# A change to a kernel

A Trainium2 kernel in raw Bass. Each change is traced through the code before it is run; then its result is given, and at the end why.

## The inputs

The reference program's inputs, by name, type and shape:

~~~text
L0_attn_x: float32 [8, 1024, 256]
L0_attn_W_kv: float32 [256, 64]
L0_attn_g_kv: float32 [64]
L0_attn_W_kdec: float32 [64, 256]
L0_attn_W_vdec: float32 [64, 256]
L0_attn_W_q: float32 [256, 128]
L0_attn_W_qdec: float32 [128, 256]
L0_attn_W_krope: float32 [256, 512]
L0_attn_W_qrope: float32 [128, 512]
L0_attn_W_o: float32 [256, 256]
L0_ffn_Wm: float32 [256, 256]
L0_ffn_bm: float32 [256]
L0_ffn_expert_emb: float32 [32, 16]
L0_ffn_W1: float32 [16, 32, 128]
L0_ffn_b1: float32 [16, 128]
L0_ffn_W2: float32 [16, 128, 32]
L0_ffn_b2: float32 [16, 32]
L0_ffn_Wo: float32 [256, 256]
L0_ffn_bo: float32 [256]
L0_c: float32 [8, 256]
L0_wmod: float32 [256, 1536]
~~~

## The kernel

This version passes the check below. Parts that the changes do not touch are left out, as marked.

~~~python
from contextlib import ExitStack
import numpy as np
import concourse.bass as bass
from concourse import mybir
F32 = mybir.dt.float32
F32R = mybir.dt.float32r
BF16 = mybir.dt.bfloat16
ALU = mybir.AluOpType
ACT = mybir.ActivationFunctionType
AX = mybir.AxisListType
P = 128
B, T, C = 8, 1024, 256
NT = T // P
CH = C // P
NH, HD, RD = 16, 16, 32
QD = HD + RD
KVR, QR = 64, 128
HG = 4
# ... lines 19 to 22 left out
VW = 32
# ... lines 24 to 26 left out
FH, FD, NE, FI = 8, 32, 16, 128
XS = 3 * FD + 2
EPS_RMS, EPS_LN = 1e-6, 1e-5
HALF = 512
# ... lines 31 to 39 left out
def build(nc, dram):
    L = Names()
    L.x = dram["x"]
    L.w_kv = dram["w_kv"]
    L.g_kv = dram["g_kv"]
    L.w_kdec = dram["w_kdec"]
    L.w_vdec = dram["w_vdec"]
    L.w_q = dram["w_q"]
    L.w_qdec = dram["w_qdec"]
    L.w_krope = dram["w_krope"]
    L.w_qrope = dram["w_qrope"]
    L.w_o = dram["w_o"]
    L.wm = dram["wm"]
    L.bm = dram["bm"]
    L.emb = dram["emb"]
    L.w1 = dram["w1"]
    L.b1 = dram["b1"]
    L.w2 = dram["w2"]
    L.b2 = dram["b2"]
    L.wo = dram["wo"]
    L.bo = dram["bo"]
    L.cvec = dram["cvec"]
    L.wmod = dram["wmod"]
    L.cos_t = dram["cos_t"]
    L.sin_t = dram["sin_t"]
    L.out = dram["out"]
# ... lines 66 to 70 left out
    with root:
        L.mod_dram = nc.dram_tensor("mod_rows", [B, 6, C], F32, kind="Internal").ap()
        L.gt_dram = nc.dram_tensor("gate_rows", [FH * NE, T], F32, kind="Internal").ap()
        L.ident = sb("ident", [P, P])
        L.maskd = sb("maskd", [P, HALF])
        L.halves = sb("halves", [P, 2])
        L.wqs = sb("wqs", [P, CH, QR])
        L.wkvs = sb("wkvs", [P, CH, KVR])
        L.wkr = sb("wkr", [P, CH, NH * RD])
        L.wqr = sb("wqr", [QR, NH * RD])
        L.wqc = sb("wqc", [QR, NH * HD])
        L.wkvd = sb("wkvd", [P, 2, C])
        L.neg1 = sb("neg1", [1, P])
        L.ones = sb("ones", [2, P])
        L.gkv = sb("gkv", [P, 1])
        L.wos = sb("wos", [P, CH, C])
        L.wms = sb("wms", [P, CH, C])
        L.wfs = sb("wfs", [P, CH, C])
        L.embd = sb("embd", [P, 4 * NE])
        L.w1s = sb("w1s", [XS, NE, FI], F32R)
        L.w2s = sb("w2s", [P, NE, FD])
        L.b2c = sb("b2c", [P, NE])
        L.bmc = sb("bmc", [P, CH])
        L.bor = sb("bor", [P, C])
        L.cos = sb("cos", [P, T])
        L.sin = sb("sin", [P, T])
        L.rank = sb("rank", [P, NE])
        L.mhalf = sb("mhalf", [P, NT])
        L.xs = sb("xs", [P, NT, C])
        L.gate = sb("gate", [P, 2, C])
        L.moda = sb("moda", [P, 2, CH])
        L.modc = sb("modc", [P, 2, CH])
        L.stat = sb("stat", [P, NT, 6])
        L.mv = sb("mv", [P, NT, 2])
        L.vare = sb("vare", [P, NT])
        L.rstd = sb("rstd", [P, NT])
        L.kvar = sb("kvar", [P, NT])
        L.kstd = sb("kstd", [P, NT])
        L.tiny = sb("tiny", [P, 2])
        L.tstat = sb("tstat", [P, 4, 6])
        L.tmv = sb("tmv", [P, 4, 2])
        L.tvar = sb("tvar", [P, 4])
        L.tstd = sb("tstd", [P, 4])
        L.ao = sb("ao", [P, NT, C])
        L.rs = sb("rs", [P, 2, 4, HG])
        L.ps = root.enter_context(nc.psum_tensor("ps", [P, 8, HALF], F32))
        def bank(n, k=1):
            return L.ps[:, n:n + k, :].rearrange("p b c -> p (b c)")
        L.s_w = sem("s_w")
        L.s_wd = sem("s_wd")
        L.s_ws = sem("s_ws")
        L.s_wm = sem("s_wm")
        L.s_c = sem("s_c")
        L.s_out = sem("s_out")
        L.s_cv = sem("s_cv")
        L.s_w0 = sem("s_w0")
        L.s_w1 = sem("s_w1")
        L.s_wl = sem("s_wl")
        L.s_ph = sem("s_ph")
        L.s_pk = sem("s_pk")
        L.s_pw = sem("s_pw")
        L.s_pm = sem("s_pm")
        L.s_pv = sem("s_pv")
        L.s_pp = sem("s_pp")
        L.s_pa = sem("s_pa")
        routing = ["st", "ad", "rs", "xn", "hi", "lo", "r", "e", "x2", "gd", "one"]
        L.names_a = ["a_x", "a_mod", "p_rt", "p_sh", "p_add", "p_ng", "p_c2", "p_c3", "p_mq2", "p_mk2", "p_mq3", "p_mk3", "c_s", "c_exp",
                     "c_sel", "c_pv", "c_o", "c_rp", "c_rd", "c_ra", "c_rs", "c_mf", "c_row20", "c_row30", "c_row11",
                     "c_row21", "c_row31", "d0_w", "d1_one"] + [f"d0_{x}" for x in routing]
        L.names_b = ["e_l1", "e_gelu", "e_l2", "e_gb0", "e_gb1", "e_gb2", "e_gb3", "e_gy", "e_add", "e_xb", "e_nx", "e_nm",
                     "e_nst", "e_nr", "e_nn", "f_p", "f_v", "f_a", "f_sq", "f_sh", "f_rt", "f_add", "f_ks", "f_mf", "f_mq0", "f_mk0", "f_mq1",
                     "f_mk1", "f_cq", "f_ck", "f_cc", "f_ng", "f_row00", "f_row01", "f_row10", "f_one"] \
            + [f"d1_{x}" for x in routing[:-1]]
        L.S = {n: sem(n) for n in L.names_a + L.names_b}
# ... lines 145 to 147 left out
        L.bank, L.clear = bank, clear
# ... lines 149 to 151 left out
        L.lay = lay
# ... lines 153 to 157 left out
class Regions:
# ... lines 159 to 177 left out
    def place(self, L):
        self.begin("front")
        L.va = self.take("front", NT, NH, VW)
        base = self.at["front"]
        L.ht = self.take("front", CH, T)
        L.qct = self.take("front", T)
        L.ck = self.take("front", 2, T)
        L.rc = self.take("front", 2, T)
        L.rt = self.take("front", 3, 2, HALF)
        L.mx0 = self.take("front", NG, 4 * HG)
        L.mx1 = self.take("front", NG, 4 * HG, 2)
        L.mxf = self.take("front", 4 * HG)
        L.mr = self.take("front", 4, P)[0:4 * HG]
        L.gm = self.take("front", 6, 4 * FH)
        self.begin("front", base)
        L.at = self.take("front", CH, HALF)
        L.xn2 = self.take("front", 4, C)
        L.h2t = self.take("front", CH, HALF)
        L.lg, L.ea, L.eb, L.ec = [self.take("front", 4 * FH, NE) for _ in range(4)]
        L.thi = self.take("front", CH, HALF).bitcast(F32R)
        L.tlo = self.take("front", CH, HALF).bitcast(F32R)
        L.t32 = self.take("front", CH, HALF)
# ... lines 200 to 202 left out
        qk = [self.take("heads", 2, T) for _ in range(2)] + [self.take("wide", 2, T) for _ in range(6)]
        L.q2, L.k2 = qk[0::2], qk[1::2]
        self.begin("wide")
        L.x2 = self.take("wide", 2, FH, HALF)[0:XS].bitcast(F32R)
        L.gb = self.take("wide", 4, 2, HALF)
        self.begin("rest")
        L.wfg = self.take("rest", CH, C)
        L.bog = self.take("rest", C)
        own = self.at["rest"]
        L.wog = self.take("rest", CH, C)
        shared = self.at["rest"]
        L.pt = self.take("rest", PTS, 2, HALF)
        L.ot = self.take("rest", 2, HALF)
        self.begin("rest", REST_WORDS - 2 * HALF)
        L.junk_a = [self.take("rest", HALF) for _ in range(2)]
        self.begin("rest", shared)
        L.hm = self.take("rest", 4, T)
        L.ct = self.take("rest", CH, T)
        L.gy = self.take("rest", 3, HALF)
        L.kvt = self.take("rest", HALF)
# ... lines 223 to 225 left out
        L.junk_b = [part, self.take("rest", HALF)]
# ... lines 227 to 234 left out
def load_shift(sp, L, n):
    md = L.mod_dram[n:n + 1]
    for j in range(2):
        for h in range(CH):
            sp.dma_start(L.moda[:, j, h:h + 1],
                         md[:, j, h * P:(h + 1) * P].rearrange("a (p o) -> (a p) o", o=1)).then_inc(L.S["e_nm"], 16)
# ... lines 241 to 244 left out
def norm_stats(v, L):
# ... lines 246 to 252 left out
    v.tensor_scalar(L.vare[:, :], L.mv[:, :, 1], EPS_LN, None, ALU.add).then_inc(S["e_nst"], 1)
# ... lines 254 to 268 left out
PAIRS = [masked_pairs(0), [(((i, 0, pr),),) for i in range(4, 8) for pr in range(2)]]
for k, pair in enumerate(masked_pairs(1)):
    PAIRS[1].insert(2 + 2 * k, pair)
ROWS = [(0, 0), (0, 1), (1, 0), (2, 0), (3, 0), (1, 1), (2, 1), (3, 1)]
def key_range(i, n):
# ... lines 274 to 281 stand in the diff
    def __init__(self, items, banks, filled, read, rope0, moved, junk, before, alone=False):
        self.banks, self.filled, self.read, self.rope0, self.moved, self.junk = banks, filled, read, rope0, moved, junk
        self.before, self.alone = before, alone
        self.start, self.end, self.frees, self.last_masked = {}, {}, [], {}
        done, masked = {"v": 0, "a": 0}, None
        for item in items:
            e = READER.get(item[0], "v")
            self.start[item] = len(self.frees)
            for _ in range(USES.get(item[0], 1)):
                done[e] += 1
                self.frees.append((read[e], done[e]))
            self.end[item] = (read[e], done[e])
            if item[0] == "pair" and item[2][0][1] == item[2][0][0] // 4:
                self.last_masked[item], masked = masked, item
    def last(self, bank):
        n = self.banks.index(bank)
        return self.frees[max(u for u in range(len(self.frees)) if u % len(self.banks) == n)]
    def wait(self, eng, L, item):
        name, count = self.end[item]
        eng.wait_ge(L.S[name], count)
def ring_write(pe, L, R, item, k=0):
    u = R.start[item] + k
    if u >= len(R.banks):
        name, count = R.frees[u - len(R.banks)]
        pe.wait_ge(L.S[name], count)
    elif R.banks[u] in R.before:
        name, count = R.before[R.banks[u]]
        pe.wait_ge(L.S[name], count)
    return L.bank(R.banks[u % len(R.banks)])
def ring_read(eng, L, R, item, k=0):
    u = R.start[item] + k
    eng.wait_ge(L.S[R.filled], u + 1)
    return L.bank(R.banks[u % len(R.banks)])
def item_matmuls(pe, L, R, item):
    S, kind = L.S, item[0]
    if kind in USES and not USES[kind]:
# ... lines 318 to 324 stand in the diff
        for i, n, pr in parts:
            keys = key_range(i, n)
            w = keys.stop - keys.start
            for hh in range(2):
                rows = slice(HP * hh, HP * hh + QD)
                mm = pe.matmul(outs[hh][:, at:at + w], L.q2[g][rows, pr, i * P:(i + 1) * P].bitcast(F32R),
                               L.k2[g][rows, pr, keys].bitcast(F32R), start=True, stop=True)
                if (i, n, pr) == parts[-1]:
                    mm.then_inc(S[R.filled], 1)
            at += w
        return
    if kind == "kc":
        R.wait(pe, L, ("std",))
        cols = slice(item[1] * P, (item[1] + 1) * P)
        outs = [ring_write(pe, L, R, item, c) for c in range(2)]
        for c in range(2):
            rows = slice(KVR * c, KVR * c + KVR)
            pe.matmul(outs[c], L.wkvd[rows, 0, cols], L.kvt[rows, :], start=True, stop=True).then_inc(S[R.filled], 1)
        return
    if kind == "v":
        R.wait(pe, L, ("std",))
        outs = [ring_write(pe, L, R, item, c) for c in range(2)]
        for t in range(2):
            tokens = slice((2 * item[1] + t) * P, (2 * item[1] + t + 1) * P)
            for c in range(2):
                rows = slice(KVR * c, KVR * c + KVR)
                mm = pe.matmul(outs[c][:, t * C:(t + 1) * C], L.kvt[rows, tokens], L.wkvd[rows, 1, :], start=True, stop=True)
                if t:
                    mm.then_inc(S[R.filled], 1)
        return
    out = ring_write(pe, L, R, item)
    if kind == "ht":
        c, j = item[1:]
        pe.wait_ge(S["e_nn"], 4 * c + 4)
        for t in range(4):
            mm = pe.transpose(out[:, t * P:(t + 1) * P], L.xn[:, 4 * c + t, j * P:(j + 1) * P], L.ident[:, :])
    elif kind == "qct":
        c = item[1]
        R.wait(pe, L, ("ht", c, CH - 1))
        for k in range(CH):
            mm = pe.matmul(out, L.wqs[:, k, :], L.ht[:, k, half(c)], start=(k == 0), stop=(k == CH - 1))
    elif kind == "kvt":
        R.wait(pe, L, ("ht", 1, CH - 1))
        for k in range(CH):
            for c in range(2):
# ... lines 370 to 376 stand in the diff
        if isk:
            for k in range(CH):
                mm = pe.matmul(out, L.wkr[:, k, hd], L.ht[:, k, half(c)], start=(k == 0), stop=(k == CH - 1))
        else:
            mm = pe.matmul(out, L.wqr[:, hd], L.qct[:, half(c)], start=True, stop=True)
    elif kind == "sum":
        R.wait(pe, L, ("kvt",))
        for t in range(4):
            mm = pe.matmul(out[:, 2 * t:2 * t + 2], L.kvsq[:, t * P:(t + 1) * P], L.halves[:, :], start=True, stop=True)
    elif kind == "qc":
        h, c = item[1:]
        R.wait(pe, L, ("qct", c))
        mm = pe.matmul(out, L.wqc[:, h * P:(h + 1) * P], L.qct[:, half(c)], start=True, stop=True)
    elif kind == "std":
        pe.wait_ge(S["f_ks"], 1)
        for t in range(4):
            for c in range(2):
                mm = pe.matmul(out[KVR * c:KVR * c + KVR, t * P:(t + 1) * P],
                               L.kstd[:, 4 * c + t:4 * c + t + 1].broadcast_to([P, KVR]), L.ident[:, :], start=True, stop=True)
    elif kind == "row":
# ... lines 397 to 399 left out
        else:
            R.wait(pe, L, ("pair", g, *PAIRS[0][-1]))
        mm = pe.transpose(out[0:4 * HG, 0:P], L.mxf if c else L.mx0[:, g, :], L.ident[:, :])
    elif kind == "sums":
        m = item[1]
        pe.wait_ge(S["c_o"], m + 1)
        for t in range(4):
            mm = pe.transpose(out[:, t * P:(t + 1) * P], L.ot[:, m % 2, t * P:(t + 1) * P], L.ident[:, :])
    elif kind == "tr":
        c, j = item[1:]
        R.wait(pe, L, ("sums", SEQ.index((NG - 1, c))))
        for t in range(4):
            mm = pe.transpose(out[:, t * P:(t + 1) * P], L.ao[:, 4 * c + t, j * P:(j + 1) * P], L.ident[:, :])
    elif kind == "o":
        c, n = item[1:]
        R.wait(pe, L, ("tr", c, CH - 1))
        if c == 0:
            pe.wait_ge(S["d0_w"], 5)
        for t in range(2):
            for k in range(CH):
                mm = pe.matmul(out[:, t * C:(t + 1) * C], L.at[:, k, (2 * n + t) * P:(2 * n + t + 1) * P], L.wog[:, k, :],
                               start=(k == 0), stop=(k == CH - 1))
    elif kind == "tr2":
        c, j = item[1:]
        pe.wait_ge(S[f"d{c}_xn"], 4)
        for t in range(4):
            mm = pe.transpose(out[:, t * P:(t + 1) * P], L.xn2[:, t, j * P:(j + 1) * P], L.ident[:, :])
    elif kind == "tm":
        c, j = item[1:]
        R.wait(pe, L, ("tr2", c, CH - 1))
        for k in range(CH):
            mm = pe.matmul(out, L.wms[:, k, j * P:(j + 1) * P], L.h2t[:, k, :], start=(k == 0), stop=(k == CH - 1))
    elif kind == "lg":
        c = item[1]
        R.wait(pe, L, ("tm", c, CH - 1))
        for t in range(4):
            for j in range(CH):
                o = t * P + j * 4 * NE
                mm = pe.matmul(out[:, o:o + 4 * NE], L.t32[:, j, t * P:(t + 1) * P], L.embd[:, :], start=True, stop=True)
    elif kind == "gt":
        c = item[1]
        pe.wait_ge(S[f"d{c}_r"], 17)
        for t in range(4):
            mm = pe.transpose(out[:, t * P:(t + 1) * P], L.eb[:, t * FH:(t + 1) * FH, :].rearrange("p a b -> p (a b)"),
                              L.ident[:, :])
    elif kind == "out":
        n = item[1]
        pe.wait_ge(S["e_add"], 30 * (n // 2 + 1))
        for t in range(2):
            for k in range(CH):
                mm = pe.matmul(out[:, t * C:(t + 1) * C], L.ct[:, k, (2 * n + t) * P:(2 * n + t + 1) * P], L.wfg[:, k, :],
                               start=(k == 0), stop=(k == CH - 1))
    mm.then_inc(S[R.filled], 1)
def item_vector(v, L, R, item):
# ... lines 454 to 457 left out
    if kind == "pair":
        g, parts = item[1:]
        for hh in range(2):
            src = ring_read(v, L, R, item, hh)
            at = 0
            for i, n, pr in parts:
                w = key_range(i, n).stop - n * HALF
                m = (2 * hh + pr) * 4 + i % 4
                dst = L.mx1[:, g, m, n:n + 1] if i // 4 else L.mx0[:, g, m:m + 1]
# ... lines 467 to 476 left out
    elif kind == "rmax":
        g = item[1]
        R.wait(v, L, ("pair", g, *PAIRS[1][-1]))
        v.tensor_reduce(L.mxf, L.mx1[:, g, :, :], AX.X, ALU.max).then_inc(S["c_mf"] if g else S["f_mf"], 1)
    elif kind == "row":
        g, c = item[1:]
        src = ring_read(v, L, R, item)
        v.tensor_copy(L.mr[:, ROWS.index((g, c)) % 4, :], src[0:4 * HG, 0:P]).then_inc(read, 1)
    elif kind == "sums":
# ... lines 486 to 493 left out
        dst = L.ao[:, 4 * c:4 * c + 4, g * HG * HD:(g + 1) * HG * HD]
        v.tensor_tensor(dst.rearrange("p t (h d) -> p t h d", d=HD), src[:, :, :, 0:HD],
                        L.rs[:, m % 2, :, :].unsqueeze(3).broadcast_to([P, 4, HG, HD]), ALU.mult).then_inc(read, 1)
    elif kind == "rope":
        r = item[1]
        n = r - R.rope0
        src = ring_read(v, L, R, item)
        if n >= 3:
            v.wait_ge(S["p_add"] if R.rope0 else S["f_add"], n - 2)
        v.stream_shuffle(L.rt[:, r % 3, 1, :], src, SWAP).then_inc(S["p_sh"] if R.rope0 else S["f_sh"], 1)
# ... lines 504 to 510 stand in the diff
                        ALU.add).then_inc(read, 1)
    elif kind == "kvt":
        src = ring_read(v, L, R, item)
        v.tensor_copy(L.kvt, src).then_inc(S["f_sq"], 1)
        v.wait_ge(S["f_sq"], 1)
        v.tensor_tensor(L.kvsq, src, L.kvt, ALU.mult).then_inc(read, 1)
    elif kind == "sum":
        src = ring_read(v, L, R, item)
        v.tensor_scalar(L.kvar[:, :].rearrange("p (c t) -> p t c", c=2), src[:, 0:NT].rearrange("p (t c) -> p t c", c=2), 1.0 / KVR, EPS_RMS, ALU.mult, ALU.add).then_inc(read, 1)
    elif kind == "std":
        src = ring_read(v, L, R, item)
        v.wait_ge(S["f_sq"], 1)
        v.tensor_tensor(L.kvt, src, L.kvt, ALU.mult).then_inc(read, 1)
    elif kind == "o":
# ... lines 525 to 529 left out
        v.tensor_tensor(rows, src, rows, ALU.add).then_inc(read, 1)
        R.wait(v, L, item)
        for t in range(2):
            v.bn_stats(L.tstat[:, 2 * n + t, :], L.xs[:, 4 * c + 2 * n + t, :]).then_inc(S[f"d{c}_st"], 1)
    elif kind == "stats":
# ... lines 535 to 539 left out
        v.tensor_scalar(L.tvar[:, :], L.tmv[:, :, 1], EPS_LN, None, ALU.add).then_inc(S[f"d{c}_st"], 1)
# ... lines 541 to 546 left out
    elif kind == "tr2":
# ... lines 548 to 551 left out
        v.tensor_scalar(L.h2t[:, j, :], src, L.modc[:, 1, j:j + 1], L.modc[:, 0, j:j + 1], ALU.mult,
                        ALU.add).then_inc(read, 1)
# ... lines 554 to 558 left out
    elif kind == "lg":
        src = ring_read(v, L, R, item)
        v.tensor_copy(L.lg.rearrange("p a b -> p (a b)"), src).then_inc(read, 1)
        R.wait(v, L, item)
# ... lines 563 to 567 left out
    elif kind == "out":
# ... lines 569 to 572 left out
        v.tensor_tensor(rows, src, rows, ALU.add).then_inc(read, 1)
def item_scalar(act, nc, L, R, item):
# ... lines 575 to 584 left out
    elif kind == "tm":
# ... lines 586 to 588 left out
        R.wait(act, L, item)
        nc.scalar.copy(L.thi[:, j, :], L.t32[:, j, :]).then_inc(S[f"d{c}_hi"], 1)
    elif kind == "qct":
        src = ring_read(act, L, R, item)
        nc.scalar.copy(L.qct[:, half(item[1])], src).then_inc(read, 1)
    elif kind == "qc":
# ... lines 595 to 597 left out
    elif kind == "kc":
# ... lines 599 to 603 left out
            src = ring_read(act, L, R, item, c).rearrange("p (t h d) -> p t h d", t=2, d=HD)
            for t in range(2):
                ins = nc.scalar.copy(L.va[:, 4 * c + 2 * item[1] + t, :, 0:HD], src[:, t, :, :])
            ins.then_inc(read, 1)
def item_pool(g, L, R, item):
# ... lines 609 to 615 stand in the diff
        g.wait_ge(turned, n + 1)
        R.wait(g, L, item)
# ... lines 618 to 623 stand in the diff
        g.tensor_tensor(L.rc[:, isk, half(c)], L.rt[:, r % 3, 0, :], L.rt[:, r % 3, 1, :], ALU.add).then_inc(added, 1)
    elif kind == "sum":
        R.wait(g, L, item)
        g.tensor_tensor(L.kstd[:, :], L.kvar[:, :], L.mhalf[:, :], ALU.pow).then_inc(S["f_ks"], 1)
# ... lines 628 to 637 left out
def move_rope(sp, L, g, k, done):
    dst = (L.q2, L.k2)[k][g]
    for h in range(HG):
        base = HP * (h % 2)
        sp.dma_start(dst[base:base + RD, h // 2, :], L.rc[RD * h:RD * h + RD, k, :]).then_inc(done, 16)
def move_content(sp, L, k, heads, done):
    dst, src = (L.q2, L.k2)[k], (L.cq, L.ck)[k]
    for head in heads:
        base, h = HP * (head % 2) + RD, head % 8
        sp.dma_start(dst[head // HG][base:base + HD, head % HG // 2, :],
                     src[HD * h:HD * h + HD, head // 8, :]).then_inc(done, 16)
# ... lines 649 to 654 left out
def move_neg(sp, L, g, done):
    for hh in range(2):
        sp.dma_start(L.k2[g][HP * hh + MROW:HP * hh + MROW + 1, :, :].rearrange("o h (t p) -> o (h t) p", p=P),
                     L.neg1[:, :].unsqueeze(1).broadcast_to([1, 2 * NT, P])).then_inc(done, 16)
# ... lines 659 to 667 left out
def move_gates(sp, L, R, c):
    R.wait(sp, L, ("gt", c))
    sp.dma_start(L.gt_dram[:, half(c)], L.gt[c]).then_inc(L.S[f"d{c}_gd"], 16)
def front_queries(sp, L, R):
    S = L.S
    move_neg(sp, L, 0, S["f_ng"])
    R.wait(sp, L, ("qc", 0, 1))
    move_content(sp, L, 0, range(HG), S["f_cq"])
    sp.wait_ge(S["f_add"], 2)
    move_rope(sp, L, 0, 0, S["f_mq0"])
def front_keys(sp, L, R):
    S = L.S
    R.wait(sp, L, ("kc", 0))
    move_content(sp, L, 1, range(HG), S["f_ck"])
    sp.wait_ge(S["f_add"], 4)
    move_rope(sp, L, 0, 1, S["f_mk0"])
def front_second(sp, L):
    S = L.S
    move_neg(sp, L, 1, S["f_ng"])
    for k in range(2):
        move_content(sp, L, k, range(HG, 2 * HG), S["f_cc"])
        sp.wait_ge(S["f_add"], 4 + 2 * k + 2)
        move_rope(sp, L, 1, k, S["f_m" + "qk"[k] + "1"])
def front_row(sp, L, R, g, c):
    R.wait(sp, L, ("row", g, c))
    move_row(sp, L, g, c, L.S[f"f_row{g}{c}"])
FRONT_MOVED = {0: [("f_mq0", 16 * HG), ("f_mk0", 16 * HG), ("f_cq", 16 * HG), ("f_ck", 16 * HG)],
               1: [("f_mq1", 16 * HG), ("f_mk1", 16 * HG), ("f_cc", 16 * 2 * HG)]}
def choose(v, L, c, k):
# ... lines 697 to 730 left out
    elif k == 13:
        ins = v.tensor_tensor(ea, ea, eb, ALU.add)
    elif k == 14:
        v.wait_ge(S[f"d{c}_e"], 1)
        ins = v.tensor_reduce(z, ec, AX.X, ALU.add)
# ... lines 736 to 742 left out
class Opening:
    def __init__(self, nc, e):
# ... lines 745 to 748 left out
        self.wmo = e.lay.view("rest", 1280, CH, 6 * C)
        self.ct = e.lay.view("rest", 4352, CH, B)
        self.cs = e.lay.view("rest", 4368, CH, B)
        self.m01 = e.lay.view("rest", 5376, 2 * C)[0:B]
        self.m25 = e.lay.view("rest", 8448, 4, C)[0:B]
        self.g1 = e.lay.view("rest", 0, 2, C)[0:B]
# ... lines 755 to 767 stand in the diff
            (e.wkvs[:, :, :], e.w_kv.rearrange("(k p) n -> p k n", p=P)),
            (e.wqr[:, :], e.w_qrope), (e.cos[:, :], e.cos_t), (e.sin[:, :], e.sin_t),
            (e.wqc[:, :], e.w_qdec), (e.wkr[:, :, :], e.w_krope.rearrange("(k p) n -> p k n", p=P)),
        ] + [(e.wkvd[KVR * k:KVR * k + KVR, n, :], w) for k in range(2) for n, w in enumerate((e.w_kdec, e.w_vdec))] \
            + [(e.gkv[KVR * k:KVR * k + KVR, :], e.g_kv.rearrange("(p o) -> p o", o=1)) for k in range(2)]
        w1t = self.w1t
        self.late = [
# ... lines 775 to 779 left out
            (e.w2s[:, :, :], e.w2.rearrange("e i o -> i e o")),
            (e.bmc[:, :], e.bm.rearrange("(k p) -> p k", p=P)),
            (e.bor[:, :], e.bo.partition_broadcast(P)),
        ] + [(e.b2c[FD * k:FD * k + FD, :], e.b2.rearrange("e o -> o e")) for k in range(4)]
# ... lines 784 to 805 stand in the diff
        g.memset(e.ident[:, :], 0.0).then_inc(e.s_c, 1)
        g.memset(e.maskd[:, :], 0.0).then_inc(e.s_c, 1)
        g.memset(e.mhalf[:, :], -0.5).then_inc(e.s_c, 1)
        g.memset(e.neg1[:, :], -1.0).then_inc(e.s_c, 1)
        g.memset(e.ones[:, :], 1.0).then_inc(e.s_c, 1)
        for k in range(NE):
            g.memset(e.rank[:, k:k + 1], float(NE - k)).then_inc(e.s_c, 1)
        g.wait_ge(e.s_c, 3)
        g.affine_select(out=e.ident[:, :], in_=e.ident[:, :], compare_op=ALU.not_equal, fill=1.0,
                        base=0, pattern=[[-1, P]], channel_multiplier=1).then_inc(e.s_c, 1)
        g.affine_select(out=e.maskd[:, HALF - P:], in_=e.maskd[:, HALF - P:], compare_op=ALU.is_ge, fill=NEG,
                        base=0, pattern=[[-1, P]], channel_multiplier=1).then_inc(e.s_c, 1)
        g.wait_ge(e.s_c, self.consts)
# ... lines 819 to 821 left out
        for item in self.items:
            item_pool(g, e, self.R, item)
        g.wait_ge(e.s_pw, 1)
        g.tensor_tensor(self.w1l, self.w1t, self.w1h.bitcast(F32), ALU.subtract).then_inc(e.s_pw, 1)
    def scalar(self, act):
# ... lines 827 to 842 stand in the diff
            act.dma_start(e.w1s[a:b, :, :].bitcast(F32), src[a:b, :, :].bitcast(F32)).then_inc(e.s_ws, 16)
    def tensor(self, pe):
        e, R = self.e, self.R
        def modulation(n):
            for k in range(CH):
                mm = pe.matmul(e.bank(n)[0:B, :], self.cs[:, k, :], self.wmo[:, k, n * HALF:(n + 1) * HALF],
                               start=(k == 0), stop=(k == CH - 1))
# ... lines 850 to 855 stand in the diff
            if item[0] in ("kvt", "rope"):
                pe.wait_ge(e.s_w, self.early_done)
            if item == ("sum",):
                pe.wait_ge(e.s_ph, 1)
# ... lines 860 to 868 stand in the diff
        modulation(2)
        for item in self.second[1:]:
            item_matmuls(pe, e, R, item)
    def vector(self, v):
        e, R = self.e, self.R
# ... lines 874 to 890 stand in the diff
        ga = m[:, 0::3, :]
        v.wait_ge(e.s_pm, 1)
        self.R.wait(v, e, self.second[-1])
        v.tensor_scalar(m[:, 2, :], m[:, 2, :], 1.0, None, ALU.add).then_inc(e.s_pm, 1)
# ... lines 895 to 901 left out
        v.scalar_tensor_tensor(out=ga, in0=g1, scalar=-1.0, in1=g2, op0=ALU.add, op1=ALU.mult).then_inc(e.s_pm, 1)
SEQ = [(0, 0), (1, 0), (0, 1), (2, 0), (3, 0), (1, 1), (2, 1), (3, 1)]
MAIN = [(g, c, j) for g, c in SEQ for j in range(4 * c + 4)]
NM = len(MAIN)
NU = 2 * 2 * NE * 2
NQ = NU // 2
AHEAD = 2
EARLY = 3
PLACES = [(1, 0), (2, 0), (3, 0), (5, 0), (7, 0)]
PLACES += [(s, part) for s in range(9, 37) for part in range(2 - s % 2)]
def attend_slots(img):
    slots = [([], [], []) for _ in range(NM)]
    if img:
        slots[1][1].extend([("out", 2), ("out", 3)])
        places = PLACES
        pairs = [("pair", 1, *p) for p in PAIRS[1][AHEAD:AHEAD + 5]]
        pairs += [("pair", g, *p) for g in (2, 3) for p in PAIRS[0]]
        pairs += [("pair", 1, *p) for p in PAIRS[1][AHEAD + 5:]]
        pairs += [("pair", g, *p) for g in (2, 3) for p in PAIRS[1]]
    else:
# ... lines 922 to 932 stand in the diff
    ropes = {s: ("rope", 8 + k) for k, s in enumerate((0, 2, 3, 4, 5, 6, 7, 8) if img else (3, 5, 6, 7, 8, 9, 10, 11))}
    for (s, part), pair in zip(places, pairs):
        if part and img and s and s in ropes:
            slots[s][1].append(ropes.pop(s))
        slots[s][part].append(pair)
    for s, rope in ropes.items():
        slots[s][1].append(rope)
    for s, g in ((21, 1), (29, 2), (37, 3)):
        slots[s][0].insert(0, ("rmax", g))
    for s, row in ((13, (2, 0)), (17, (3, 0)), (21, (1, 1)), (29, (2, 1)), (37, (3, 1))):
        slots[s][2].append(("row", *row))
    for m, gc in enumerate(SEQ[:-1]):
        last = max(s for s, step in enumerate(MAIN) if step[:2] == gc)
        slots[last + 2][2].append(("sums", m))
    slots[27][1].append(("tr", 0, 0))
    slots[28][1].append(("tr", 0, 1))
    slots[32][1].append(("o", 0, 0))
    slots[33][1].extend([("o", 0, 1), ("stats", 0)])
    slots[34][1].append(("xn", 0))
    slots[37][1].extend([("tr2", 0, 0), ("tr2", 0, 1)])
    slots[38][1].append(("tm", 0, 0))
    slots[39][1].extend([("tm", 0, 1), ("tlo", 0, 0)])
    slots[40][1].extend([("tlo", 0, 1), ("lg", 0), ("chain", 0, 1), ("chain", 0, 2)])
    slots[41][1].append(("exp", 0))
    for k in range(3, 18):
        slots[41 + (k - 3) // 3][1].append(("chain", 0, k))
    slots[46][2].append(("gt", 0))
    return slots
def expert_slots(img):
    slots = [[] for _ in range(NQ)]
# ... lines 963 to 994 left out
    at(25, ("kc", 1), ("rope", 4))
    at(26, ("rope", 5))
    at(27, ("rope", 6), ("rope", 7))
    wanted = [(0, p) for p in PAIRS[0] + PAIRS[1]] + [(1, p) for p in PAIRS[0] + PAIRS[1][:AHEAD]]
    steps = [28, 30, 32, 34, 35] + [37, 38, 39, 41, 42, 44, 45, 47, 48, 49, 50, 51, 52] + [53, 55, 57, 59, 60, 61, 62]
    for q, (g, p) in zip(steps, wanted):
        at(q, ("pair", g, *p))
    at(36, ("row", 0, 0))
    at(53, ("rmax", 0))
    at(63, ("row", 0, 1), ("row", 1, 0))
    return slots
# ... lines 1006 to 1012 left out
def all_images(nc, L, O):
    bank, S = L.bank, L.S
    PVB, L2, HM, GB, GY = 4, 4, 4, 4, 3
    moved = {0: [], 1: [], 2: [("p_mq2", 16 * HG), ("p_mk2", 16 * HG), ("p_c2", 16 * 8)], 3: [("p_mq3", 16 * HG), ("p_mk3", 16 * HG), ("p_c3", 16 * 8)]}
    aslots, eslots, RA, RE = [], [], [], []
    for img in range(B):
        aslots.append(attend_slots(img))
# ... lines 1020 to 1026 stand in the diff
    diag = [j >= 4 * c for g, c, j in MAIN]
    diag_upto = [2 * sum(diag[:N + 1]) for N in range(NM)]
    with nc.Block() as block:
        @block.tensor
        def _(pe):
            def scores(img, N, pr):
# ... lines 1033 to 1035 left out
                if j == 0 and pr == 0:
# ... lines 1037 to 1041 left out
                        pe.wait_ge(S["p_ng"], 64)
                    elif c == 0:
                        pe.wait_ge(S["f_ng"], 64)
                if u >= 2:
                    pe.wait_ge(S["c_exp"], u - 1)
# ... lines 1047 to 1053 stand in the diff
                    pe.wait_ge(S[name], count)
                for hh in range(2):
                    rows = slice(HP * hh, HP * hh + MROW + 1)
                    mm = pe.matmul(bank(2 * (u % 2) + hh)[:, 0:HALF - f],
                                   L.k2[g][rows, pr, j * P:(j + 1) * P],
                                   L.q2[g][rows, pr, c * HALF + f:(c + 1) * HALF], start=True, stop=True)
                mm.then_inc(S["c_s"], 1)
            def values(img, N):
# ... lines 1062 to 1066 left out
                if N == 0 and img:
                    pe.wait_ge(S["e_gy"], NQ - 1)
                    RE[img - 1].wait(pe, L, ("v", 1))
                elif N == 0:
                    pe.wait_ge(S["f_one"], 2)
                    O.R.wait(pe, L, ("v", 1))
                    name, count = O.R.last(PVB)
                    pe.wait_ge(S[name], count)
                if j == 0 and SEQ.index((g, c)):
                    pe.wait_ge(S["c_o"], SEQ.index((g, c)))
                for h in range(HG):
                    u = 2 * N + h // 2
                    mm = pe.matmul(bank(PVB)[h * VW:(h + 1) * VW, f:HALF], L.va[:, j, HG * g + h, :],
                                   L.pt[:, u % PTS, h % 2, f:HALF], start=(j == 0), stop=(j == 4 * c + 3))
                mm.then_inc(S["c_pv"], 1)
            def inner(u):
# ... lines 1083 to 1090 left out
                for k in range(2):
                    mm = pe.matmul(bank(2 * (u % 2) + k), L.w1s[:, e, :], L.x2[:, c, 4 * j + 2 * p + k, :],
                                   start=True, stop=True)
                mm.then_inc(S["e_l1"], 1)
            def outer(img, q):
# ... lines 1096 to 1099 left out
                elif q == 1:
                    name, count = RA[img].last(L2 + 1)
                    pe.wait_ge(S[name], count)
                else:
                    pe.wait_ge(S["c_o"], len(SEQ))
                for h in range(4):
                    mm = pe.matmul(bank(L2 + q % 2)[FD * h:FD * h + FD, :], L.w2s[:, e, :],
                                   L.hm[:, (2 * q + h // 2) % HM, (h % 2) * HALF:(h % 2 + 1) * HALF],
                                   start=True, stop=True)
                mm.then_inc(S["e_l2"], 1)
            O.tensor(pe)
            for img in range(B):
                for s, (between, behind, front) in enumerate(aslots[img]):
                    if img == 0 and s == 36:
                        pe.wait_ge(L.s_wd, 64)
                        pe.wait_ge(L.s_ws, 64)
                        pe.wait_ge(L.s_wl, O.late_done)
# ... lines 1117 to 1141 left out
        def _(act):
# ... lines 1143 to 1155 left out
            def outputs(m, N):
# ... lines 1157 to 1159 left out
                nc.scalar.copy(L.ot[:, m % 2, :], bank(PVB)).then_inc(S["c_o"], 1)
            def gelu(u):
# ... lines 1162 to 1166 left out
                nc.scalar.activation(L.hm[:, u % HM, :], bank(2 * (u % 2), 2), ACT.Gelu).then_inc(S["e_gelu"], 1)
# ... lines 1168 to 1184 left out
        def _(v):
            def gated(q):
                c, j, e, _ = unit(2 * q)
# ... lines 1188 to 1193 left out
                if e == 0:
                    dst = L.ct[:, j, c * HALF:(c + 1) * HALF]
                else:
                    if k > GY:
                        v.wait_ge(S["e_add"], k - GY)
                    dst = L.gy[:, k % GY, :]
                v.scalar_tensor_tensor(out=dst, in0=bank(L2 + q % 2), scalar=L.b2c[:, e:e + 1],
                                       in1=L.gb[:, q // 2 % GB, q % 2, :], op0=ALU.add,
                                       op1=ALU.mult).then_inc(S["e_gy"], 1)
            def add_last(q):
                c, j, e, _ = unit(2 * q)
                k = 15 * (q // NE) + e
                v.wait_ge(S["e_add"], k - 1)
                dst = L.ct[:, j, c * HALF:(c + 1) * HALF]
                v.tensor_tensor(dst, dst, L.gy[:, k % GY, :], ALU.add).then_inc(S["e_add"], 1)
            O.vector(v)
            O.R.wait(v, L, O.second[-1])
            for img in range(B):
                for s, (between, behind, front) in enumerate(aslots[img]):
                    if s == 0 and img:
# ... lines 1214 to 1220 stand in the diff
                            v.wait_ge(L.s_wl, O.late_done)
                        v.wait_ge(S["a_mod"], 96)
                        for k in range(CH):
                            v.tensor_tensor(L.wog[:, k, :], L.wos[:, k, :], L.gate[:, 0, :],
# ... lines 1225 to 1228 left out
                for q in range(NQ):
# ... lines 1230 to 1233 left out
                    if q == 8 and img + 1 < B:
                        norm_first(v, L)
                    if q == 9 and img + 1 < B:
                        norm_stats(v, L)
                    if q in (10, 11) and img + 1 < B:
# ... lines 1239 to 1247 left out
        def _(g):
            def select(N):
                _, c, j = MAIN[N]
# ... lines 1251 to 1257 left out
            def add(q):
                c, j, e, _ = unit(2 * q)
# ... lines 1260 to 1263 left out
                dst = L.ct[:, j, c * HALF:(c + 1) * HALF]
                g.tensor_tensor(dst, dst, L.gy[:, k % GY, :], ALU.add).then_inc(S["e_add"], 1)
            O.gpsimd(g)
            bog = L.bog[:, :].unsqueeze(1).broadcast_to([P, 4, C])
            for img in range(B):
# ... lines 1269 to 1277 left out
                for q in range(NQ):
                    if q == 0:
                        g.wait_ge(S["d0_xn"], 4)
                        g.wait_ge(S["d0_w"], 5)
                        g.tensor_tensor(L.xs[:, 0:4, :], L.xs[:, 0:4, :], bog, ALU.add).then_inc(S["e_xb"], 1)
# ... lines 1283 to 1288 left out
                    if q == 17:
                        g.wait_ge(S["d1_xn"], 4)
                        g.tensor_tensor(L.xs[:, 4:8, :], L.xs[:, 4:8, :], bog, ALU.add).then_inc(S["e_xb"], 1)
# ... lines 1292 to 1294 left out
        def _(sp):
            def store(img, c, R):
                dst = L.out[img:img + 1].rearrange("a (t p) c -> p (a t) c", p=P)
                for n in (2 * c, 2 * c + 1):
                    R.wait(sp, L, ("out", n))
                    sp.dma_start(dst[:, 2 * n:2 * n + 2, :], L.xs[:, 2 * n:2 * n + 2, :]).then_inc(L.s_out, 16)
            def load_rows(img):
# ... lines 1302 to 1312 left out
                for k, j in enumerate((2, 5)):
                    sp.dma_start(L.gate[:, k, :], md[:, j, :].broadcast_to([P, C])).then_inc(S["a_mod"], 16)
            def load_gates(g):
                c, j, e, _ = unit(4 * g)
                if g >= GB:
                    sp.wait_ge(S["e_gy"], 2 * (g - GB) + 2)
                for h in range(4):
                    row = (4 * j + h) * NE + e
# ... lines 1321 to 1333 left out
            def first_heads_in():
                O.R.wait(sp, L, ("qc", 1, 1))
                O.R.wait(sp, L, ("kc", 1))
# ... lines 1337 to 1345 left out
            for img in range(B):
# ... lines 1347 to 1356 left out
                if img == 0:
                    sp.wait_ge(L.s_pm, 7)
                    sp.dma_start(L.mod_dram[:, 2:6, :], O.m25).then_inc(L.s_wm, 16)
                    sp.wait_ge(L.s_wm, 32)
                load_rows(img)
                for g, c in ROWS[3:]:
                    RA[img].wait(sp, L, ("row", g, c))
# ... lines 1364 to 1375 left out
                for g in range(NQ // 2):
# ... lines 1377 to 1379 left out
                    if g == 5 and more:
                        R.wait(sp, L, ("tr", 1, CH - 1))
# ... lines 1382 to 1402 left out
            sp.wait_ge(L.s_out, 64 * B)
# ... lines 1404 to 1425 left out
~~~

## The check

Each version is built for the chip and then run in the instruction-level simulator with its race detector on. The run must end, and the outputs must be finite and agree with the reference within bounds. A version can fail by a data race, a semaphore race, a deadlock, NaN or inf, wrong values, a read of memory that it has not written, or a refusal by the build. The simulator fills memory that was never written with NaN and refuses most reads of bytes that still belong to an earlier tile.

## Change 1, to the kernel above

~~~diff
--- before.py
+++ after.py
@@ -274,8 +274,8 @@
     return slice(n * HALF, min((n + 1) * HALF, (i + 1) * P))
 def half(c):
     return slice(c * HALF, (c + 1) * HALF)
-def rope_of(r):
-    return r // 4, r // 2 % 2, r % 2
+def rope_of(r, keys_first):
+    return r // 4, (r // 2 + keys_first) % 2, r % 2
 USES = {"pair": 2, "kc": 2, "v": 2, "rmax": 0, "stats": 0, "xn": 0, "tlo": 0, "chain": 0, "exp": 0}
 READER = {kind: "a" for kind in ("qct", "qc", "kc", "v", "tr", "tm")}
 class Ring:
@@ -318,7 +318,7 @@
         return
     if kind == "pair":
         g, parts = item[1:]
-        for name, count in R.moved[g]:
+        for name, count in R.moved[g] if item[2:] == tuple(PAIRS[0][0]) else []:
             pe.wait_ge(S[name], count)
         outs = [ring_write(pe, L, R, item, hh) for hh in range(2)]
         at = 0
@@ -370,7 +370,7 @@
                 mm = pe.matmul(out[KVR * c:KVR * c + KVR, :], L.wkvs[:, k, :], L.ht[:, k, half(c)], start=(k == 0),
                                stop=(k == CH - 1))
     elif kind == "rope":
-        g, isk, c = rope_of(item[1])
+        g, isk, c = rope_of(item[1], R.alone)
         if g < 2:
             R.wait(pe, L, ("ht", c, CH - 1) if isk else ("qct", c))
         hd = slice(g * HG * RD, (g + 1) * HG * RD)
@@ -504,7 +504,7 @@
         v.tensor_tensor(L.rt[:, r % 3, 0, :], src, L.cos[:, half(r % 2)], ALU.mult).then_inc(read, 1)
     elif kind == "ht":
         c, j = item[1:]
-        if item == ("ht", 0, 0):
+        if item == ("ht", 0, 0) and not R.alone:
             v.wait_ge(S["e_nm"], 64)
         src = ring_read(v, L, R, item)
         v.tensor_scalar(L.ht[:, j, half(c)], src, L.moda[:, 1, j:j + 1], L.moda[:, 0, j:j + 1], ALU.mult,
@@ -609,7 +609,8 @@
     S, kind = L.S, item[0]
     if kind == "rope":
         r = item[1]
-        n, isk, c = r - R.rope0, r // 2 % 2, r % 2
+        n = r - R.rope0
+        _, isk, c = rope_of(r, R.alone)
         shuffled, turned, added = [S[x] for x in (("p_sh", "p_rt", "p_add") if R.rope0 else ("f_sh", "f_rt", "f_add"))]
         g.wait_ge(shuffled, n + 1)
         g.tensor_tensor(L.rt[:, r % 3, 1, :], L.rt[:, r % 3, 1, :], L.sin[:, half(c)], ALU.mult).then_inc(turned, 1)
@@ -618,6 +619,7 @@
         if r in (4, 6, 12, 14):
             g.wait_ge(S[("p_m" if R.rope0 else "f_m") + "qk"[isk] + ("2" if R.rope0 else "0")], 16 * HG)
         if r == 8 and not R.alone:
+            g.wait_ge(S["f_mq1"], 16 * HG)
             g.wait_ge(S["f_mk1"], 16 * HG)
         if r == 0 and not R.alone:
             g.wait_ge(S["d1_x2"], 16 * 24)
@@ -755,13 +757,14 @@
         self.g2 = e.lay.view("rest", 768, 2, C)[0:B]
         self.wmod = e.wmod.rearrange("(k p) n -> p k n", p=P)
         items = [("ht", c, j) for c in range(2) for j in range(CH)]
-        items += [("kvt",), ("qct", 0), ("qct", 1), ("sum",), ("rope", 0), ("rope", 1), ("std",), ("qc", 0, 0), ("qc", 0, 1)]
-        items += [("kc", 0), ("rope", 2), ("rope", 3), ("v", 0), ("v", 1), ("qc", 1, 0), ("qc", 1, 1), ("kc", 1)]
-        items += [("rope", r) for r in range(4, 8)]
+        items += [("rope", 0), ("rope", 1), ("kvt",), ("qct", 0), ("qct", 1), ("sum",), ("rope", 2), ("rope", 3), ("std",)]
+        items += [("qc", 0, 0), ("qc", 0, 1), ("kc", 0), ("v", 0), ("v", 1), ("rope", 4), ("rope", 5)]
+        pairs = [("pair", 0, *p) for p in PAIRS[0]]
+        items += pairs[0:1] + [("qc", 1, 0)] + pairs[1:2] + [("qc", 1, 1)] + pairs[2:3] + [("kc", 1)]
+        items += pairs[3:4] + [("rope", 6)] + pairs[4:5] + [("rope", 7)]
         self.items = items
-        self.first = [("pair", 0, *p) for p in PAIRS[0]]
-        self.second = [("row", 0, 0)] + [("pair", 1, *p) for p in PAIRS[0][:EARLY]]
-        self.R = Ring(items + self.first + self.second, (3, 4, 5, 6, 7), "f_p", {"v": "f_v", "a": "f_a"}, 0, FRONT_MOVED,
+        self.second = [("row", 0, 0)] + [("pair", 0, *p) for p in PAIRS[1][:EARLY]]
+        self.R = Ring(items + self.second, (3, 4, 5, 6, 7), "f_p", {"v": "f_v", "a": "f_a"}, 0, FRONT_MOVED,
                       e.junk_b, {}, True)
         self.early = [
             (e.wqs[:, :, :], e.w_q.rearrange("(k p) n -> p k n", p=P)),
@@ -784,22 +787,32 @@
         self.consts = 6 + NE + 2
         self.early_done, self.late_done = 16 * len(self.early), 16 * len(self.late)
     def sync(self, sp):
-        e, R = self.e, self.R
+        e, R, S = self.e, self.R, self.e.S
         sp.dma_start(self.ct[:, 0, :], e.cvec[:, 0:P].rearrange("b p -> p b")).then_inc(e.s_cv, 16)
         sp.dma_start(self.ct[:, 1, :], e.cvec[:, P:C].rearrange("b p -> p b")).then_inc(e.s_cv, 16)
         sp.dma_start(self.wmo[:, :, 0:HALF], self.wmod[:, :, 0:HALF]).then_inc(e.s_w0, 16)
         load_rows_in(sp, e, 0)
         for dst, src in self.early:
             sp.dma_start(dst, src).then_inc(e.s_w, 16)
-        sp.wait_ge(e.s_pv, 2)
+        sp.dma_start(self.wmo[:, :, HALF:], self.wmod[:, :, HALF:]).then_inc(e.s_w1, 16)
+        for dst, src in self.late:
+            sp.dma_start(dst, src).then_inc(e.s_wl, 16)
+        sp.wait_ge(e.s_c, self.consts)
+        move_neg(sp, e, 0, S["f_ng"])
+        sp.wait_ge(e.s_pv, 4)
         sp.dma_start(e.mod_dram[:, 0:2, :].rearrange("b j c -> b (j c)"), self.m01).then_inc(e.s_wm, 16)
-        sp.wait_ge(e.s_wm, 16)
-        load_shift(sp, e, 0)
-        sp.dma_start(self.wmo[:, :, HALF:], self.wmod[:, :, HALF:]).then_inc(e.s_w1, 16)
-        front_queries(sp, e, R)
-        front_keys(sp, e, R)
-        front_second(sp, e)
-        front_row(sp, e, R, 0, 0)
+        for g in range(2):
+            for k in (1, 0):
+                if g:
+                    R.wait(sp, e, ("kc", 1) if k else ("qc", 1, 1))
+                    move_content(sp, e, k, range(HG, 2 * HG), S["f_cc"])
+                sp.wait_ge(S["f_add"], 4 * g + 4 - 2 * k)
+                move_rope(sp, e, g, k, S["f_m" + "qk"[k] + str(g)])
+                if (g, k) == (0, 0):
+                    move_neg(sp, e, 1, S["f_ng"])
+                    sp.wait_ge(e.s_wm, 16)
+                if (g, k) == (1, 1):
+                    front_row(sp, e, R, 0, 0)
     def gpsimd(self, g):
         e = self.e
         g.memset(e.embd[:, :], 0.0).then_inc(e.s_c, 1)
@@ -827,16 +840,20 @@
         nc, e = self.nc, self.e
         act.wait_ge(e.s_cv, 32)
         nc.scalar.activation(self.cs[:, :, :], self.ct[:, :, :], ACT.Silu).then_inc(e.s_pa, 1)
-        for dst, src in self.late:
-            act.dma_start(dst, src).then_inc(e.s_wl, 16)
         for item in self.items:
             item_scalar(act, nc, e, self.R, item)
+            if item == ("qc", 0, 1):
+                self.R.wait(act, e, item)
+                move_content(act, e, 0, range(HG), e.S["f_cq"])
+            if item == ("kc", 0):
+                self.R.wait(act, e, item)
+                move_content(act, e, 1, range(HG), e.S["f_ck"])
         act.wait_ge(e.s_wl, self.late_done)
         nc.scalar.copy(self.w1h, self.w1t).then_inc(e.s_pw, 1)
         act.wait_ge(e.s_c, 1)
         for k in range(4):
             act.dma_start(e.embd[FD * k:FD * k + FD, NE * k:NE * k + NE], e.emb).then_inc(e.s_wd, 16)
-        act.wait_ge(e.s_pp, 3)
+        act.wait_ge(e.s_pp, 4)
         nc.scalar.copy(self.m25.rearrange("b j c -> b (j c)"), e.bank(1, 2)[0:B, :]).then_inc(e.s_pm, 1)
         act.wait_ge(e.s_pw, 2)
         for src, a, b in ((self.w1h, 0, 32), (self.w1l, 32, 64), (self.w1h, 64, 97), (self.w1l, 97, 98)):
@@ -850,6 +867,11 @@
             mm.then_inc(e.s_pp, 1)
         pe.wait_ge(e.s_pa, 1)
         pe.wait_ge(e.s_w0, 16)
+        for n in range(2 * CH):
+            for k in range(CH):
+                mm = pe.matmul(e.bank(1)[:, n * B:(n + 1) * B], self.wmo[:, k, n * P:(n + 1) * P], self.cs[:, k, :],
+                               start=(k == 0), stop=(k == CH - 1))
+        mm.then_inc(e.s_pp, 1)
         modulation(0)
         pe.wait_ge(e.s_c, self.consts)
         for item in self.items:
@@ -860,9 +882,8 @@
             if item == ("kc", 0):
                 pe.wait_ge(e.s_pk, 1)
             item_matmuls(pe, e, R, item)
-        for item in self.first:
-            item_matmuls(pe, e, R, item)
         pe.wait_ge(e.s_w1, 16)
+        pe.wait_ge(e.s_pv, 2)
         modulation(1)
         for item in self.second[:1]:
             item_matmuls(pe, e, R, item)
@@ -874,17 +895,21 @@
         v.wait_ge(e.s_c, self.consts)
         v.tensor_reduce(e.halves[:, :], e.ident[:, :].rearrange("p (c k) -> p c k", c=2), AX.X,
                         ALU.add).then_inc(e.s_ph, 1)
-        v.wait_ge(e.s_pp, 1)
-        v.tensor_copy(self.m01, e.bank(0)[0:B, :]).then_inc(e.s_pv, 1)
-        v.wait_ge(e.s_pv, 1)
-        v.tensor_scalar(self.m01[:, C:], self.m01[:, C:], 1.0, None, ALU.add).then_inc(e.s_pv, 1)
         norm_first(v, e)
         norm_stats(v, e)
+        shift = e.bank(1)[:, 0:2 * CH * B].rearrange("p (j h b) -> p j h b", j=2, h=CH)
+        v.wait_ge(e.s_pp, 1)
+        v.tensor_copy(e.moda[:, 0, :], shift[:, 0, :, 0]).then_inc(e.s_pv, 1)
+        v.tensor_scalar(e.moda[:, 1, :], shift[:, 1, :, 0], 1.0, None, ALU.add).then_inc(e.s_pv, 1)
+        v.wait_ge(e.s_pp, 2)
+        v.tensor_copy(self.m01, e.bank(0)[0:B, :]).then_inc(e.s_pv, 1)
+        v.wait_ge(e.s_pv, 3)
+        v.tensor_scalar(self.m01[:, C:], self.m01[:, C:], 1.0, None, ALU.add).then_inc(e.s_pv, 1)
         norm_rows(v, e, 0)
         norm_rows(v, e, 1)
         v.wait_ge(e.s_w, self.early_done)
         v.tensor_scalar(e.wkvd[:, :, :], e.wkvd[:, :, :], e.gkv[:, 0:1], None, ALU.mult).then_inc(e.s_pk, 1)
-        for item in self.items + self.first + self.second:
+        for item in self.items + self.second:
             item_vector(v, e, R, item)
     def modulated_gates(self, v):
         e, m, g1, g2 = self.e, self.m25, self.g1, self.g2
@@ -922,11 +947,11 @@
         per_slot = [(0, 2), (1, 2), (2, 3), (3, 2), (4, 3), (5, 3), (8, 2), (9, 1), (10, 2), (11, 2), (12, 3), (13, 1), (14, 2), (15, 1),
                     (16, 2), (17, 2), (18, 2), (19, 1), (20, 2)] + [(s, 1 if s in (22, 23, 27, 29, 31, 33) else 2) for s in range(21, 37)]
         places = [(s, 2 * k // n) for s, n in per_slot for k in range(n)]
-        second = [("pair", 1, *p) for p in PAIRS[1]]
-        pairs = [("pair", 1, *p) for p in PAIRS[0][EARLY:]] + [("pair", 0, *p) for p in PAIRS[1]]
+        early, second = [("pair", 0, *p) for p in PAIRS[1][EARLY:]], [("pair", 1, *p) for p in PAIRS[1]]
+        pairs = early[:1] + [("pair", 1, *p) for p in PAIRS[0]] + early[1:]
         pairs += second[:5] + [("pair", 2, *p) for p in PAIRS[0]] + second[5:6] + [("pair", 3, *p) for p in PAIRS[0]] + second[6:]
         pairs += [("pair", g, *p) for g in (2, 3) for p in PAIRS[1]]
-        slots[0][2].append(("row", 1, 0))
+        slots[2][1].append(("row", 1, 0))
         slots[6][0].append(("rmax", 0))
         slots[6][1].append(("row", 0, 1))
     assert len(places) == len(pairs)
@@ -1020,7 +1045,7 @@
         eslots.append(expert_slots(img))
         before = {5: ("e_gy", NQ), 6: RE[-1].last(6), 7: RE[-1].last(7)} if img else {b: O.R.last(b) for b in (5, 6, 7)}
         RA.append(Ring([item for slot in aslots[img] for part in slot for item in part], (6, 7, 5), "c_rp",
-                       {"v": "c_rd", "a": "c_ra"}, 8, moved, L.junk_a, before))
+                       {"v": "c_rd", "a": "c_ra"}, 8, moved if img else moved | {1: FRONT_MOVED[1]}, L.junk_a, before))
         RE.append(Ring([item for slot in eslots[img] for item in slot] + [("out", 2), ("out", 3)] * (img + 1 == B), (6, 7),
                        "f_p", {"v": "f_v", "a": "f_a"}, 0, FRONT_MOVED, L.junk_b,
                        {6: RA[img].last(6), 7: RA[img].last(7)}))
@@ -1047,7 +1072,7 @@
                 elif img:
                     pe.wait_ge(S["e_gelu"], NU - 1 + u)
                 elif u == 0:
-                    pe.wait_ge(L.s_pv, 1)
+                    pe.wait_ge(L.s_pv, 3)
                     pe.wait_ge(L.s_pm, 1)
                 else:
                     name, count = O.R.last(3)
@@ -1214,7 +1239,7 @@
                         gated(NQ - 1)
                     for item in between + behind + front:
                         item_vector(v, L, RA[img], item)
-                    if s == 10 and img == 0:
+                    if s == 7 and img == 0:
                         O.modulated_gates(v)
                     if s == 22:
                         if img == 0:
~~~

### Trace

1. The hunks in order:
- `rope_of` takes `keys_first`. In the opening ring keys and queries swap, which touches `rc[:, isk]`.
- `FRONT_MOVED` waits stay only on the first masked pair of each group.
- `ht` drops the `e_nm` wait in the opening.
- The Pool rope item gains a wait on `f_mq1`.
- Opening items are reordered, with group 0 `PAIRS[0]` interleaved. `second` becomes row (0,0) plus three group 0 pairs of `PAIRS[1]`.
- `sync`: late loads and the rest of `wmo` are issued early, `load_shift` is gone, and keys move before queries.
- `scalar`: content moves go to the ACT queue, and `s_pp` 3 becomes 4.
- `tensor`: eight matmuls into bank 1 and a wait on `s_pv` 2.
- `vector`: `moda` is filled from PSUM, and `s_pv` counts to 4.
- `attend_slots`: new pair order, and row (1,0) goes to slot 2.
- `moved` for image 0, `s_pv` 3 in scores, and modulated gates at slot 7.

2. Rope numbering. With `R.alone` True, r=0,1 give (0, keys, c=0,1), r=2,3 give group 0 queries, r=4,5 group 1 keys and r=6,7 group 1 queries. Pool at r=4 has isk=1 and waits for `f_mk0` 64 before overwriting `rc[:,1]`; at r=6 it waits for `f_mq0`. In the main ring r=8 overwrites `rc[:,0]`, last read by `f_mq1`, now the later move. The added wait covers it, and r=10 is behind the `f_mk1` wait.

3. Is any reader of the moved heads left without a wait? `item[2:] == tuple(PAIRS[0][0])` compares 1-tuples of parts. In the opening the first group 0 pair is `pairs[0]`. In image 0 `early[:1]` is group 0, then group 1 starts with `PAIRS[0][0]`, whose `moved[1]` is now `FRONT_MOVED[1]`. Expert slots begin each group with `PAIRS[0]`, and groups 2 and 3 do too. PE is in order, so later pairs follow the wait.

4. PSUM shift path. For n=0..3 the output is `bank(1)[:, 8n:8n+8]`, lhsT [128,128], rhs [128,8], and the k=0,1 matmuls are adjacent. The Trainium skill (PSUM) says a start matmul clears only the bits of the bank, so finished column groups keep their data. `s_pp` counts shift 1, modulation(0) 2, modulation(1) 3, modulation(2) 4. The vector engine reads bank 1 at `s_pp` 1 while PE writes bank 0. Modulation(1) rewrites bank 1 only after `s_pv` 2, when both `moda` reads are done.

5. Does `ht` read `moda` stale on the same engine? The Trainium skill (Vector engine) says a same-engine read after write needs a semaphore. `moda` writes raise `s_pv` to 1 and 2, the `m01` copy to 3, and `v.wait_ge(e.s_pv, 3)` precedes everything else. That wait closes both `moda` and the add on `m01`. The value is shift and 1+scale in column b=0, with j=n//2 and h=n%2, matching the old DMA layout.

6. Sync queue, run by hand. `move_neg` reads `neg1` after `s_c` reaches `consts`. `s_pv` 4 precedes the `m01` store. Then f_add 2 → keys 0; f_add 4 → queries 0; `move_neg` 1 (`f_ng` 64); `s_wm` 16; `kc` 1, content, f_add 6, keys 1; row (0,0); `qc` (1,1), content, f_add 8, queries 1. The thresholds 4g+4-2k are 2, 4, 6, 8, the counts after each pair of ropes.

7. Is there a cycle? PE pair[0] needs `f_mk0`, `f_mq0` (ropes 0..3), `f_cq` and `f_ck`. ACT issues the last two after `qc` (0,1) and `kc` 0, both before pair[0] on PE. Sync waits for `kc` 1 only after issuing group 0 moves. Row (0,0) needs modulation(1), whose `s_w1` load is already issued and whose `s_pv` 2 is early. Pool handles rope 0 and 1, then sum, and std waits for `f_ks` after those; vector reaches rope 3 with only f_add 1 required. No edge returns.

8. Content sources. Heads 4..7 have head//8 = 0, so they read `cq[:,0]` and `ck[:,0]`, written by `qc` 0 and `kc` 0. Sync's waits on later ACT reads cover these. Each of `f_cq` and `f_ck` receives four increments of 16 and is waited at 64; `f_cc` gets eight and is waited at 128.

9. Does any early write hit live bytes? `m01` spans words 5376..5888 of "rest", inside `pt`. The first exp needs scores, which follow the row (0,0) move, issued after `s_wm` 16; that row wait lies in lines left out. The early `wmo` tail stays in 1280..4352, away from `ct` and `cs`. Moving keys before `kvt` finishes could matter if a front buffer shared `k2[0]`; but the earlier code wrote the `k2[0]` row by `move_neg` with no order against `norm_rows` or `kvsq`, so such an alias would already have raced. `m25` overlaps `kvt` at 8960..9472, yet `s_pp` 4 follows `kc` 1 on PE.

10. Masked pairs now write `junk_b` before `kc` 1 reads `kvt`. `part` is defined in lines left out; `kvt` is a separate `take`, so the printed lines show no overlap. `kvsq` is dead after `sum`.

11. Attend slots. The step lists imply 5 and 13 pairs, so the new total is 10+5+13+5+5+26 = 64, as before. Index 0 is the group 0 pair, indices 1..5 group 1: slot 0 part 1, slot 1 both parts, slot 2 part 0 twice. Row (1,0) in slot 2 part 1 follows them. Its scores start at step 4, a lead of two slots, the same as row (0,1) at slot 6 for step 8. `early[1:]` ends at index 14 in slot 5, before `rmax` 0 in slot 6; the three earlier `mx1` writes are closed by `O.R.wait(v, L, O.second[-1])`.

12. Bank handover. Scores u=0 use banks 0 and 1: `s_pv` 3 says `m01` was copied from bank 0, and `s_pm` 1 says banks 1 and 2 were. Gates at slot 7 wait for `s_pm` 1 and the last opening item, both complete by then on their own engines. `e_nm` now stays at 0 in the opening; its only printed wait there is skipped by `not R.alone`.

13. Nothing traced fails. The riskiest new access is vector reading `moda` after writing it from bank 1, closed by `v.wait_ge(e.s_pv, 3)`. The remaining doubt is `junk_b` placement and the sync order for rows in lines left out. The forecast is that the version passes.

Verdict before the run: it passes the check (chance of passing: 80 in 100).

### Result

The version passed the check. It also gave the right result on a Trainium2 chip.

## Why change 1 passed

A near version failed with a data race:

~~~text
RaceCondition: Single-core race (core 0)
READ(neg1) without proper synchronization with prior op WRITE(neg1) which is Pool instruction #9, but this READ is only synchronized with Pool instructions through #4. The current op is SDMA packets on HWDGE queue of SP (qSPDynamicHW) engines 0,1,2,3,4,5,6,7,8,9,10,11,12,13,14,15 (#34 on engine 0).
Prior Instruction I-31896 :  PL Memset out=[dt.float32@neg1_set:[[128, 1], [1, 128]]] mode=Const constant=3212836864  update:S[s_c]++1
[cut]
~~~

From that version to this one:

~~~diff
--- before.py
+++ after.py
@@ -319,5 +319,5 @@
     if kind == "pair":
         g, parts = item[1:]
-        for name, count in R.moved[g]:
+        for name, count in R.moved[g] if item[2:] == tuple(PAIRS[0][0]) else []:
             pe.wait_ge(S[name], count)
         outs = [ring_write(pe, L, R, item, hh) for hh in range(2)]
@@ -798,4 +798,5 @@
         for dst, src in self.late:
             sp.dma_start(dst, src).then_inc(e.s_wl, 16)
+        sp.wait_ge(e.s_c, self.consts)
         move_neg(sp, e, 0, S["f_ng"])
         sp.wait_ge(e.s_pv, 4)
@@ -804,4 +805,5 @@
             for k in (1, 0):
                 if g:
+                    R.wait(sp, e, ("kc", 1) if k else ("qc", 1, 1))
                     move_content(sp, e, k, range(HG, 2 * HG), S["f_cc"])
                 sp.wait_ge(S["f_add"], 4 * g + 4 - 2 * k)
@@ -1044,5 +1046,5 @@
         before = {5: ("e_gy", NQ), 6: RE[-1].last(6), 7: RE[-1].last(7)} if img else {b: O.R.last(b) for b in (5, 6, 7)}
         RA.append(Ring([item for slot in aslots[img] for part in slot for item in part], (6, 7, 5), "c_rp",
-                       {"v": "c_rd", "a": "c_ra"}, 8, moved, L.junk_a, before))
+                       {"v": "c_rd", "a": "c_ra"}, 8, moved if img else moved | {1: FRONT_MOVED[1]}, L.junk_a, before))
         RE.append(Ring([item for slot in eslots[img] for item in slot] + [("out", 2), ("out", 3)] * (img + 1 == B), (6, 7),
                        "f_p", {"v": "f_v", "a": "f_a"}, 0, FRONT_MOVED, L.junk_b,
~~~

The easiest break was the Sync queue's first read of `neg1`. Pool writes it with `g.memset(e.neg1[:, :], -1.0).then_inc(e.s_c, 1)`, and `move_neg` reads it by DMA.

In the kernel before the change, Sync first passed `sp.wait_ge(e.s_pv, 2)`. Both `s_pv` increments came after the vector's `v.wait_ge(e.s_c, self.consts)`, so that wait covered the memset. Change 1 moves `move_neg(sp, e, 0, S["f_ng"])` ahead of the `s_pv` wait and puts `sp.wait_ge(e.s_c, self.consts)` in front. `consts` is 6 + 16 + 2 = 24: six memsets, sixteen `rank` memsets and two selects. The wait therefore passes only when every one of them has finished, `neg1` included.

The near version lacked that line. Its message names the pair: a READ of `neg1` by SP's DMA queue against Pool instruction #9, the memset, with order proven only through #4.

The deciding rule comes from the code and the message: the write of a DMA's source by another engine must be covered by a wait on the issuing queue, directly or through another engine. The other three differences (the narrowed pair waits, the wait on `kc` or `qc`, and image 0's `moved`) were not run separately, and this message says nothing of them.

The trace in hindsight. Step 6 decided it: "`move_neg` reads `neg1` after `s_c` reaches `consts`". It did not recount 24 or say that the moved call lost the cover of `s_pv`, and step 13 named the `moda` read as riskiest instead.

The recounts hold: f_add thresholds 2, 4, 6, 8; `f_cc` 128; 64 places and 64 pairs; `early[1:]` ending at index 14 in slot 5.

Steps 9 and 10 rested partly on left-out lines: the row wait, the value of `PTS` (on which "inside `pt`" depends) and the definition of `part`. The pass leaves no race there in the simulator, and likewise none from `e_nm` staying at 0 in the opening (step 12).

To carry over. When a DMA is issued earlier on its queue, list the waits it used to follow and what they covered through other engines, then check that a wait now in front of it still covers the write of its source, counting the increments up to the threshold.
